# A change to a kernel

A Trainium2 kernel in raw Bass. Each change is traced through the code before it is run; then its result is given, and at the end why.

## The inputs

From the reference program:

~~~python
kernel_name = 'mk_xattn_ffn_d1_seqx_r4_282c24'
~~~

The reference program's inputs, by name, type and shape:

~~~text
x: float32 [32, 256, 256]
ctx_1024: float32 [32, 120, 256]
L0_xattn_Wq: float32 [256, 256]
L0_xattn_Wk: float32 [256, 256]
L0_xattn_Wv: float32 [256, 256]
L0_xattn_Wp: float32 [256, 256]
L0_xattn_bp: float32 [256]
L0_ffn_norm_weight: float32 [256]
L0_ffn_router_weight: float32 [16, 256]
L0_ffn_router_bias: float32 [16]
L0_ffn_fc1_weight: float32 [16, 1024, 256]
L0_ffn_fc1_bias: float32 [16, 1024]
L0_ffn_fc2_weight: float32 [16, 256, 1024]
L0_ffn_fc2_bias: float32 [16, 256]
~~~

## The kernel

This version passes the check below. Parts that the changes do not touch are left out, as marked.

~~~python
import concourse.bass as bass
from concourse import mybir
from contextlib import ExitStack
FP32 = mybir.dt.float32
FP32R = mybir.dt.float32r
BF16 = mybir.dt.bfloat16
FP16 = mybir.dt.float16
I32 = mybir.dt.int32
U32 = mybir.dt.uint32
ALU = mybir.AluOpType
ACT = mybir.ActivationFunctionType
AX = mybir.AxisListType
P = 128
B, S, D = 32, 256, 256
M = 120
H, DH = 16, 16
KD = D // P
TB = S // P
# ... lines 19 to 25 left out
CT = N // NC
TC = NT // NC
GT = CAP // P
GROUPS = ((0, 2), (2, 4), (4, 8), (8, 12), (12, 16))
SA, SB = 32, 16
EPS = 1e-5
SCALE = DH ** -0.5
HP = P // 2
HN, HALVES, HE = 4, 2, 2
MAX_ROW = 3
NQ = TB * HN
# ... lines 37 to 43 stand in the diff
BASE = 3
FIRST_W1, FIRST_W2, SECOND_W1 = 3, 8, 20
FE = 2
# ... lines 47 to 51 left out
def attention_phase(nc, ctx, sem, bank, ident, L, search_tiles, search_consts, x, ctxT, wq, wk, wv, wp, bp, nw, rw, rb, out, xn_table):
    def sb(name, shape, dt):
        return ctx.enter_context(nc.sbuf_tensor(name, shape, dt))
# ... lines 55 to 58 left out
    nw_sb = sb("nw_sb", [P, KD], FP32)
    rw_sb = sb("rw_sb", [P, KD, E], FP32)
# ... lines 61 to 64 left out
    ones = sb("ones", [HALVES, H * M], FP32)
    X = pair("X", [P, TB, D], FP32)
    XB = pair("XB", [P, TB, D], FP32)
    CTX = pair("CTX", [P, KD, M], FP32)
    bn1, mv1, rstd1 = pair("bn1", [P, TB, 6], FP32), pair("mv1", [P, TB, 2], FP32), pair("rstd1", [P, TB], FP32)
    ve1 = pair("ve1", [P, TB], FP32)
# ... lines 71 to 77 stand in the diff
    NM = pair("NM", [P, TB, H], FP32)
    NMT = sb("NMT", [H, S], FP32R)
    PT = pair("PT", [P, H, S], FP32)
    PVS = sb("PVS", [P, 2, 2 * S], FP32)
    OC, RC, RR = (sb(n, [P, KD, S], FP32) for n in ("OC", "RC", "RR"))
    OT = pair("OT", [P, KD, S], FP32)
    X1 = pair("X1", [P, TB, D], FP32)
    bn2, mv2, rstd2 = pair("bn2", [P, TB, 6], FP32), pair("mv2", [P, TB, 2], FP32), pair("rstd2", [P, TB], FP32)
    ve2 = pair("ve2", [P, TB], FP32)
    XN2 = pair("XN2", [P, TB, D], FP32)
    XN2T = pair("XN2T", [P, KD, S], FP32)
# ... lines 89 to 93 left out
    def score_bank(b, n):
        return bank[0:2] if known(b) and b == B - 1 and n % 2 else bank[2:4]
    pv_bank = [bank[4], bank[6]]
    value_bank, proj_bank = bank[4], bank[4]
    xn_bank, max_bank, logit_bank = bank[5], bank[5], bank[5]
    key_bank = bank[6]
# ... lines 100 to 105 stand in the diff
    qx_moved = [sem(f"qx_moved{u}") for u in range(2)]
# ... lines 107 to 113 stand in the diff
    xn_ready, xb_ready = sem("xn_ready"), sem("xb_ready")
    xnT_done, xnT_ready = sem("xnT_done"), sem("xnT_ready")
    q_done, qh_ready, ql_ready = sem("q_done"), sem("qh_ready"), sem("ql_ready")
    k_done, kh_ready, kl_ready = sem("k_done"), sem("kh_ready"), sem("kl_ready")
    v_done, va_ready = sem("v_done"), sem("va_ready")
    smax_done, max_ready = sem("smax_done"), sem("max_ready")
    nmT_done, nmT_ready = sem("nmT_done"), sem("nmT_ready")
    score_done, exp_ready = sem("score_done"), sem("exp_ready")
    pv_done, pvs0_ready, pvs1_ready = sem("pv_done"), sem("pvs0_ready"), sem("pvs1_ready")
    rr_ready, oT_ready = sem("rr_ready"), sem("oT_ready")
    proj_done, x1_ready = sem("proj_done"), sem("x1_ready")
    stats2_a, stats2_ready = sem("stats2_a"), sem("stats2_ready")
    ve2_ready, rstd2_ready = sem("ve2_ready"), sem("rstd2_ready")
    xn2_ready = sem("xn2_ready")
    xn2T_done, xn2T_ready = sem("xn2T_done"), sem("xn2T_ready")
# ... lines 129 to 134 stand in the diff
    def known(b):
        return isinstance(b, int)
    def batch(i, c, off):
        b, j = 2 * i + c - off, i + (c - off) // 2
        return b, (c - off) % 2, j, not known(b) or 0 <= b < B
    def run(eng, step, first, last):
        lo = last + 2 + (last + 2) % 2
        hi = (B + first) // 2 * 2
        for s in range(first, lo):
            step(s // 2, s % 2)
        with eng.Fori(lo // 2, hi // 2) as i:
            step(i, 0)
# ... lines 147 to 152 stand in the diff
        def load_x(b, u):
            sp.dma_start(X[u][:, :, :], x[bass.ds(b, 1), :, :].rearrange("o (t p) d -> p (o t) d", p=P)) \
                .then_inc(x_loaded[u], 16)
        def load_ctx(b, u):
            sp.dma_start(CTX[u][:, :, :], ctxT[bass.ds(b, 1), :, :].rearrange("o (k p) m -> p (o k) m", p=P)) \
# ... lines 158 to 160 left out
        for t, w, loaded in ((wk_sb, wk, wk_loaded), (wq_sb, wq, w_loaded), (wv_sb, wv, w_loaded), (wp_sb, wp, w_loaded)):
            sp.dma_start(t[:, :, :], w.rearrange("(k p) c -> p k c", p=P)).then_inc(loaded, 16)
        sp.dma_start(bp_sb[:, :], bp.rearrange("(o d) -> o d", o=1).to_broadcast([P, D])).then_inc(w_loaded, 16)
        load_x(1, 1)
        load_ctx(1, 1)
        sp.dma_start(nw_sb[:, :], nw).then_inc(w_loaded, 16)
# ... lines 167 to 173 stand in the diff
        def hold(s, value):
            wait(sp, s, value)
            if not known(value):
                sp.sem_inc(sp_passed, 1)
        def step(i, c):
# ... lines 179 to 227 stand in the diff
                    hold(v_done, b - 1)
                    hold(k_done, b - 1)
                    load_ctx(b, u)
            def store_x1():
                b, u, j, live = batch(i, c, 2)
                if live:
                    hold(x1_ready, b + 1)
                    sp.dma_start(out[bass.ds(b, 1), :, :].rearrange("o (t p) d -> p (o t) d", p=P),
                                 X1[u][:, :, :]).then_inc(x1_stored[u], 16)
            def store_xn2():
                b, u, j, live = batch(i, c, 4)
                if live:
# ... lines 240 to 259 stand in the diff
            sp.wait_ge(xn2_stored[u], 16 * (B // 2))
    @block.gpsimd
    def _(pool):
# ... lines 263 to 272 left out
        def step(i, c):
            def deviations(off, mv, ve, rstd, scale, add, stats_ready, ve_ready, rstd_ready):
                b, u, j, live = batch(i, c, off)
                if live:
                    pool.wait_ge(stats_ready, b + 1)
                    pool.sem_inc(pool_passed, 1)
                    pool.tensor_scalar(ve[u][:, :], mv[u][:, :, 1], scale, add, ALU.mult, ALU.add).then_inc(ve_ready, 1)
                    pool.wait_ge(ve_ready, b + 1)
                    pool.tensor_tensor(rstd[u][:, :], ve[u][:, :], minus_half[:, :], ALU.pow).then_inc(rstd_ready, 1)
            def normalise(src, mv, rstd, dst, ready):
                pool.sem_inc(pool_passed, 1)
                for t in range(TB):
                    ins = pool.tensor_scalar(dst[:, t, :], src[:, t, :], mv[:, t, 0:1], rstd[:, t:t + 1],
                                             ALU.subtract, ALU.mult)
                ins.then_inc(ready, 1)
            def attended():
# ... lines 289 to 295 stand in the diff
                b, u, j, live = batch(i, c, -2)
                if live:
                    wait(pool, xnT_done, b - 1)
                    pool.wait_ge(rstd1_ready, b + 1)
                    normalise(X[u], mv1[u], rstd1[u], XN[u], xn_ready)
            def rows2():
                b, u, j, live = batch(i, c, 2)
                if live and not (known(b) and b == B - 1):
                    wait(pool, xn2T_done, b - 1)
                    wait(pool, xn2_stored[u], 16 * j)
# ... lines 306 to 327 stand in the diff
        act.wait_ge(pool_const, NCONST)
        act.activation(warm[:, :], minus_half[:, 0:1], ACT.Exp)
        def step(i, c):
            def exp(k):
                b, u, j, live = batch(i, c, 0)
                if live:
                    act.wait_ge(score_done, HN * b + k // 2 + 1)
                    wait(act, pv_done, HN * (b - 2) + k // 2 + 1)
                    act.activation(PT[u][0:M, HE * k:HE * (k + 1), :], score_bank(b, k // 2)[k % 2][0:M, :], ACT.Exp, scale=SCALE) \
                        .then_inc(exp_ready, 1)
            def keep_pv(half, ready):
# ... lines 339 to 346 stand in the diff
                if live:
                    act.wait_ge(xnT_done, b + 1)
                    wait(act, q_done, b - 1)
                    act.activation(XNT[u][:, :, :], xn_bank[:, :], ACT.Copy).then_inc(xnT_ready, 1)
            def maxima():
                b, u, j, live = batch(i, c, -1)
                if live:
                    act.wait_ge(nmT_done, b + 1)
                    before = batch(i, c, 0)
# ... lines 356 to 361 stand in the diff
                    act.wait_ge(q_done, b + 1)
                    before = batch(i, c, -1)
# ... lines 364 to 369 stand in the diff
                    act.wait_ge(v_done, b + 1)
                    wait(act, pv_done, HN * (b - 1))
                    act.activation(VA[u][0:M, :, :, 0], value_bank[0:M, 0:D], ACT.Copy).then_inc(va_ready, 1)
            def keys():
                b, u, j, live = batch(i, c, -2)
                if live:
# ... lines 376 to 387 stand in the diff
                    act.wait_ge(xn2T_done, b + 1)
                    wait(act, logit_done, b - 1)
                    if known(b) and b == 0:
                        act.wait_ge(w_loaded, 16 * 7)
# ... lines 392 to 425 stand in the diff
                    dve.bn_stats(bn[:, t, :], src[:, t, :]).then_inc(stats_a, 1)
                dve.wait_ge(stats_a, t0)
                dve.sem_inc(dve_passed, 1)
                for t in range(TB):
                    ins = dve.bn_aggr(mv[:, t, :], bn[:, t, :])
                ins.then_inc(ready, 1)
# ... lines 432 to 439 stand in the diff
                b, u, j, live = batch(i, c, -2)
                if live:
                    dve.wait_ge(qh_ready, b + 1)
                    before = batch(i, c, -1)
                    if before[3]:
                        dve.wait_ge(qx_moved[before[1]], 16 * 4 * (before[2] + 1))
                    dve.tensor_tensor(QL[:, :, :], query_bank[:, :].rearrange("p (e q) -> p e q", q=S),
                                      QH[:, :, :].bitcast(FP32), ALU.subtract).then_inc(ql_ready, 1)
            def rows():
                b, u, j, live = batch(i, c, -3)
                if live:
                    dve.wait_ge(x_loaded[u], 16 * (j + 1))
                    statistics(X[u], bn1[u], mv1[u], TB * (b + 1), stats1_a, stats1_ready)
            def keep_logits():
                b, u, j, live = batch(i, c, 4)
                if live:
                    dve.wait_ge(logit_done, b + 1)
                    dve.tensor_tensor(L[:, bass.ds(TB * b, TB), :],
                                      logit_bank[:, 0:TB * E].rearrange("p (t e) -> p t e", e=E),
                                      rb_sb[:, :].rearrange("p (o e) -> p o e", o=1).to_broadcast([P, TB, E]),
                                      ALU.add).then_inc(logit_ready, 1)
            def low_keys():
                b, u, j, live = batch(i, c, -3)
                if live:
# ... lines 464 to 475 stand in the diff
                    t, n = q // HN, q % HN
                    dve.wait_ge(smax_done, NQ * b + q + 1)
                    if q == 0:
                        wait(dve, nmT_done, b - 1)
                    dve.tensor_reduce(NM[u][:, t, :].rearrange("p (f n e) -> p n e f", n=HN, e=HE)[:, n, :, :],
                                      smax_bank[q % 2][:, 0:4 * M].rearrange("p (e f m) -> p e f m", f=HALVES, m=M),
                                      axis=AX.X, op=ALU.max, negate=True).then_inc(max_ready, 1)
            def residual():
                b, u, j, live = batch(i, c, 1)
                if live:
                    dve.wait_ge(proj_done, b + 1)
                    dve.wait_ge(xb_ready, b + 1)
                    wait(dve, x1_stored[u], 16 * j)
                    wait(dve, xn2_ready, b - 1)
                    dve.tensor_tensor(X1[u][:, :, :], proj_bank[:, :].rearrange("p (t d) -> p t d", d=D), XB[u][:, :, :],
                                      ALU.add).then_inc(x1_ready, 1)
                    dve.wait_ge(x1_ready, b + 1)
                    statistics(X1[u], bn2[u], mv2[u], TB * (b + 1), stats2_a, stats2_ready)
            def last_rows():
                u, j = (B - 1) % 2, (B - 1) // 2
                dve.wait_ge(rstd2_ready, B)
                dve.wait_ge(xn2_ready, B - 1)
                dve.wait_ge(xn2T_done, B - 2)
# ... lines 499 to 507 left out
            def row_maxima(lo, hi):
                dve.tensor_reduce(mx[:, lo:hi, 0], L[:, lo:hi, :], axis=AX.X, op=ALU.max).then_inc(mx_ready, 1)
            def odd_logits():
                x = LT[:, 0:HT].bitcast(U32)
                dve.wait_ge(lt_ready, 1)
                dve.tensor_scalar(not_sign.bitcast(U32), x, 31, 1, ALU.logical_shift_right, ALU.bitwise_xor).then_inc(odd_ready, 1)
                dve.tensor_scalar(even.bitcast(U32), x, 1, 1, ALU.logical_shift_right, ALU.logical_shift_left).then_inc(odd_ready, 1)
                dve.wait_ge(odd_ready, 2)
# ... lines 516 to 527 stand in the diff
            if last == 4:
                turn_logits(B, EARLY, TC)
                row_maxima(TB * (B - 1), TB * B)
                dve.wait_ge(lt_done, 2)
# ... lines 532 to 545 stand in the diff
    def _(pe):
        pe.wait_ge(pool_const, 2)
        pe.wait_ge(wk_loaded, 16)
        def step(i, c):
            def transpose_rows(dst, src, done):
                for k in range(KD):
# ... lines 552 to 555 left out
            def keys():
                b, u, j, live = batch(i, c, -3)
                if live:
                    pe.wait_ge(ctx_loaded[u], 16 * (j + 1))
                    if known(b) and b < 3:
                        wait(pe, kl_ready, b)
                    else:
                        pe.wait_ge(pvs1_ready, b - 2)
                    for e in range(HE):
                        for k in range(KD):
                            ins = pe.matmul(key_bank[:, e * M:(e + 1) * M], wk_sb[:, k, e * P:(e + 1) * P], CTX[u][:, k, :],
                                            start=k == 0, stop=k == KD - 1)
                    ins.then_inc(k_done, 1)
            def rows():
                b, u, j, live = batch(i, c, -2)
                if live:
                    pe.wait_ge(xn_ready, b + 1)
                    if known(b) and b < 2:
                        wait(pe, xnT_ready, b)
                    elif known(b) and b < 6:
                        pe.wait_ge(nmT_ready, b - 1)
                    else:
                        pe.wait_ge(logit_ready, b - 5)
                    transpose_rows(xn_bank, XN[u], xnT_done)
            def queries():
                b, u, j, live = batch(i, c, -2)
                if live:
                    if known(b) and b == 0:
                        pe.wait_ge(w_loaded, 16 * 7)
                    pe.wait_ge(xnT_ready, b + 1)
                    if known(b) and b < 5:
                        wait(pe, ql_ready, b)
                    else:
                        pe.wait_ge(xn2T_ready, b - 4)
                    for e in range(HE):
                        for k in range(KD):
                            ins = pe.matmul(query_bank[:, e * S:(e + 1) * S], wq_sb[:, k, e * P:(e + 1) * P], XNT[u][:, k, :],
                                            start=k == 0, stop=k == KD - 1)
                    ins.then_inc(q_done, 1)
            def values():
                b, u, j, live = batch(i, c, -2)
                if live:
                    pe.wait_ge(ctx_loaded[u], 16 * (j + 1))
                    if known(b) and b < 2:
                        wait(pe, va_ready, b)
                    elif known(b) and b == 2:
                        pe.wait_ge(pvs0_ready, 1)
                    else:
                        pe.wait_ge(x1_ready, b - 2)
                    for k in range(KD):
                        ins = pe.matmul(value_bank[0:M, 0:D], CTX[u][:, k, :], wv_sb[:, k, :], start=k == 0, stop=k == KD - 1)
                    ins.then_inc(v_done, 1)
            def max_scores(q):
                b, u, j, live = batch(i, c, -1)
                if live:
                    t, n = q // HN, q % HN
# ... lines 612 to 618 stand in the diff
                        ins = pe.matmul(smax_bank[q % 2][:, e * 2 * M:(e + 1) * 2 * M], QX[u][:, HE * n + e, t * P:(t + 1) * P],
                                        KX[u][:, n, :, e, :], start=True, stop=True)
                    ins.then_inc(smax_done, 1)
            def maxima():
                b, u, j, live = batch(i, c, -1)
                if live:
                    pe.wait_ge(max_ready, NQ * (b + 1))
                    if known(b) and b + 1 >= B:
                        pe.wait_ge(logit_ready, b - 4)
                    else:
                        pe.wait_ge(xnT_ready, b + 2)
                    for t in range(TB):
                        ins = pe.transpose(max_bank[0:H, t * P:(t + 1) * P], NM[u][:, t, :], ident[:, :])
                    ins.then_inc(nmT_done, 1)
            def scores(n, off):
                b, u, j, live = batch(i, c, off)
                if live:
                    if n == 0:
                        pe.wait_ge(max_moved[u], 16 * (j + 1))
                    wait(pe, exp_ready, H // HE * b + 2 * (n - (n > 0 and known(b) and b == B - 1)))
                    for e in range(HE):
                        for f in range(HALVES):
                            own = slice(HP * f, HP * (f + 1))
                            ins = pe.matmul(score_bank(b, n)[f][0:M, e * S:(e + 1) * S], KX[u][own, n, f, e, :],
                                            QX[u][own, HE * n + e, :], start=True, stop=True)
                    ins.then_inc(score_done, 1)
            def weigh(k, off):
                b, u, j, live = batch(i, c, off)
                if live:
                    if k == 0:
                        if known(b) and b + 1 >= B:
                            pe.wait_ge(va_ready, b + 1)
                            pe.wait_ge(x1_ready, b - 1)
                        else:
                            pe.wait_ge(va_ready, b + 2)
                    if k == 2:
                        if known(b) and b + 2 >= B:
                            pe.wait_ge(pvs1_ready, b)
                        else:
                            pe.wait_ge(kl_ready, b + 3)
                    pe.wait_ge(exp_ready, H // HE * b + 2 * (k + 1))
# ... lines 660 to 664 left out
            def project():
                b, u, j, live = batch(i, c, 1)
                if live:
                    pe.wait_ge(oT_ready, b + 1)
                    if known(b) and b + 1 >= B:
                        pe.wait_ge(x1_ready, b)
                    else:
                        pe.wait_ge(pvs0_ready, b + 2)
# ... lines 673 to 677 left out
            def rows2():
                b, u, j, live = batch(i, c, 3)
                if live:
                    pe.wait_ge(xn2_ready, b + 1)
                    if known(b) and b + 4 >= B:
                        pe.wait_ge(ql_ready, B)
                        pe.wait_ge(xn2T_ready, b)
                    else:
                        pe.wait_ge(ql_ready, b + 5)
                    transpose_rows(xn2_bank, XN2[u], xn2T_done)
# ... lines 688 to 692 left out
            def keep_clock(times):
                for _ in range(times):
                    pe.matmul(bank[3][:, 0:HALVES * M], QX[0][:, 0, 0:P], KX[0][:, 0, :, 0, :], start=True, stop=True)
            def router_logits():
                b, u, j, live = batch(i, c, 3)
                if live:
                    pe.wait_ge(xn2T_ready, b + 1)
                    if known(b) and b + 4 >= B:
                        pe.wait_ge(nmT_ready, B)
                        pe.wait_ge(logit_ready, b)
                    else:
                        pe.wait_ge(nmT_ready, b + 5)
                    for t in range(TB):
                        for k in range(KD):
                            ins = pe.matmul(logit_bank[:, t * E:(t + 1) * E], XN2T[u][:, k, t * P:(t + 1) * P], rw_sb[:, k, :],
# ... lines 708 to 715 stand in the diff
            max_scores(0)
            scores(2, 0)
# ... lines 718 to 724 left out
            max_scores(5)
            rows()
# ... lines 727 to 739 stand in the diff
            values()
            scores(1, -1)
# ... lines 742 to 761 left out
def sum_experts(eng, tree, src, ready):
    for k, dst in enumerate(tree):
        w = E >> (k + 1)
        if k:
            eng.wait_ge(ready, k)
        eng.tensor_tensor(dst[:, :, :], src[:, :, 0:w], src[:, :, w:2 * w], ALU.add).then_inc(ready, 1)
        src = dst
def routed_phase(nc, ctx, sem, bank, ident, L, search_tiles, search_consts, slot_table, first_ranks, xn_table, w1T, b1, w2T, b2, nw, out):
    def sb(name, shape, dt):
        return ctx.enter_context(nc.sbuf_tensor(name, shape, dt))
# ... lines 772 to 790 left out
    rows2 = sb("rows2", [P, 2, GT, 2 * P], FP32)
    RI = pair("RI", [P, GT], I32)
    FR, first_place = pair("FR", [P, GT, P], FP32), pair("first_place", [P, GT], FP32)
    before = sb("before", [P, GT, P], FP16)
# ... lines 795 to 867 left out
    pool_passed, dve_passed = sem("pool_passed_e"), sem("dve_passed_e")
    block = ctx.enter_context(nc.Block())
    @block.sync
    def _(sp):
# ... lines 872 to 879 left out
        def load_b(e, u, first=False):
            if not first:
                sp.wait_ge(y0_ready, e)
            sp.dma_start(B2[u][:, :], b2[bass.ds(e, 1), :].to_broadcast([P, D])).then_inc(b2_loaded[u], 16)
# ... lines 884 to 896 left out
        rows = table_rows.rearrange("p j s q -> p (j s q)")
        for e in (2, 0, 1, 3):
            sp.dma_start(slot_table.rearrange("(e c j) w -> e c (j w)", e=E, c=NC)[e], rows[e:P:E, :]).then_inc(early_stored, 16)
# ... lines 900 to 917 left out
    def _(pool):
        def lookup(dst, table, rows, done, gs=range(GT)):
            for g in gs:
                pool.indirect_dma_start(out=dst[:, g, :], out_offset=None, in_=table,
                                        in_offset=bass.IndirectOffsetOnAxis(ap=rows[:, g:g + 1], axis=0)).then_inc(done, 16)
        def ranks(i, u):
            e = 2 * i + u
            pool.wait_ge(ri_ready, e - 1)
            pool.sem_inc(pool_passed, 1)
            lookup(RK[u], slot_table, RI[u], ranked[u])
        def gather(i, u):
# ... lines 929 to 931 left out
            pool.sem_inc(pool_passed, 1)
            lookup(XG[u], xn_table, II[u], gathered[u])
        def add_up(i, u, first):
# ... lines 935 to 938 left out
            pool.sem_inc(pool_passed, 1)
# ... lines 940 to 952 left out
        pool.tensor_tensor(expl, L[:, :, :], mx[:, :, :].to_broadcast([P, NT, E]), ALU.subtract).then_inc(lx_ready, 1)
# ... lines 954 to 956 left out
        pool.tensor_tensor(W1L[:, :, :], W1[:, :, :], W1H[:, :, :].bitcast(FP32), ALU.subtract).then_inc(w1l_ready, 2)
        pool.wait_ge(w2h_ready, 1)
        pool.tensor_tensor(W2L[:, :, :], W2[:, :, :], W2H[:, :, :].bitcast(FP32), ALU.subtract).then_inc(w2l_ready, 1)
        pool.wait_ge(w1h_ready, 4)
        for k in range(KD):
            pool.tensor_tensor(W1_1[:, 1, k, :, :], W1[:, k, :].rearrange("p (f c) -> p f c", c=P),
                               W1_1[:, 0, k, :, :].bitcast(FP32), ALU.subtract).then_inc(w1l_ready, 1)
# ... lines 964 to 1017 left out
        for g in range(GT):
# ... lines 1019 to 1021 left out
            pool.indirect_dma_start(out=out, in_=C[1][:, g, :], in_offset=None, compute_op=ALU.add,
                                    out_offset=bass.IndirectOffsetOnAxis(ap=IO[1][:, g:g + 1], axis=0)).then_inc(added, 16)
        pool.wait_ge(added, 16 * GT * E)
    @block.vector
    def _(dve):
# ... lines 1027 to 1031 left out
        def decide(turn, r, alone=False):
            m = 3 * ROUNDS * turn + (BASE + 3 * r)
            own = slice(0 if alone else HT, CT)
# ... lines 1035 to 1068 left out
        dve.sem_inc(count_ready, 1)
# ... lines 1070 to 1072 left out
        dve.tensor_scalar(need[:, 4:5], need[:, 2:3], need[:, 0:1], float(CAP), ALU.subtract, ALU.add).then_inc(need_ready, 1)
# ... lines 1074 to 1098 left out
        def gate_values():
# ... lines 1100 to 1107 left out
            dve.tensor_reduce(gate_total[:, :, 0], taken, axis=AX.X, op=ALU.add).then_inc(gate_step, 1)
# ... lines 1109 to 1118 left out
        def next_rows(e, u):
            dve.tensor_copy(RI[u][:, :], row_of[:, bass.ds(e + 2, 1), :].rearrange("p o r -> p (o r)")).then_inc(ri_ready, 1)
# ... lines 1121 to 1131 left out
        def pick(e, u, src, at):
# ... lines 1133 to 1137 left out
            dve.tensor_copy(all_gates[:, bass.ds(e, 1), :].rearrange("p o r -> p (o r)"), G[u][:, :]).then_inc(gate_found, 1)
# ... lines 1139 to 1146 left out
        def find(i, u, r):
            if r == 0:
                dve.wait_ge(ranked[u], 16 * GT * i)
                dve.sem_inc(dve_passed, 1)
# ... lines 1151 to 1155 left out
        def find_gates(i, u):
            e = 2 * i + u
            dve.wait_ge(ranked[u], 16 * GT * i)
            dve.sem_inc(dve_passed, 1)
# ... lines 1160 to 1163 left out
        def split_1(e, half):
            fs = slice(F // 2 * half, F // 2 * (half + 1))
            dve.wait_ge(w1h_ready, 2 * e + half + 1)
            dve.wait_ge(h_done, KF * e - KF // 2 * (1 - half))
            dve.tensor_tensor(W1L[:, :, fs], W1[:, :, fs], W1H[:, :, fs].bitcast(FP32), ALU.subtract).then_inc(w1l_ready, 1)
        def split_2(e):
            dve.wait_ge(w2h_ready, e + 1)
            dve.wait_ge(y_done, e)
            dve.tensor_tensor(W2L[:, :, :], W2[:, :, :], W2H[:, :, :].bitcast(FP32), ALU.subtract).then_inc(w2l_ready, 1)
# ... lines 1173 to 1183 left out
        def low(i, u, f):
            e = 2 * i + u
            dve.wait_ge(hh_ready, KF * e + (f + 1))
            dve.tensor_tensor(HL[u][:, f, :], HF[f % 4], HH[u][:, f, :].bitcast(FP32), ALU.subtract).then_inc(hl_ready, 1)
# ... lines 1188 to 1193 left out
        def contributions(i, u, first=False):
# ... lines 1195 to 1200 left out
            dve.tensor_copy(GK[u][:, :], all_gates[:, bass.ds(e, 1), :].rearrange("p o g -> p (o g)")).then_inc(gk_ready, 1)
# ... lines 1202 to 1247 left out
        dve.sem_inc(y0_ready, 1)
# ... lines 1249 to 1301 left out
        for g in range(GT):
            dve.wait_ge(last_done, g + 1)
            dve.tensor_tensor(Y0[:, g, :], last_bank[g][:, 0:D], B2[1][:, :], ALU.add).then_inc(last_ready, 1)
# ... lines 1305 to 1307 left out
    def _(act):
        def split_1(e, half):
            fs = slice(F // 2 * half, F // 2 * (half + 1))
            act.wait_ge(w1_loaded, 16 * (e + 1))
            act.wait_ge(h_done, KF * e - KF // 2 * (1 - half))
            act.activation(W1H[:, :, fs], W1[:, :, fs], ACT.Copy).then_inc(w1h_ready, 1)
        def split_2(e):
            act.wait_ge(w2_loaded, 16 * (e + 1))
            act.wait_ge(y_done, e)
            act.activation(W2H[:, :, :], W2[:, :, :], ACT.Copy).then_inc(w2h_ready, 1)
        def gelu(i, u, f):
# ... lines 1319 to 1322 left out
            act.activation(HF[f % 4], h_bank[f % 4][:, :], ACT.Gelu, bias=B1[:, bass.ds(KF * e + f, 1)]).then_inc(hf_ready, 1)
        def high(i, u, f):
            e = 2 * i + u
            act.wait_ge(hf_ready, KF * e + (f + 1))
            act.activation(HH[u][:, f, :], HF[f % 4], ACT.Copy).then_inc(hh_ready, 1)
# ... lines 1328 to 1343 left out
        for r in range(ALONE, 30):
            signs(r)
            if FIRST_W1 <= r < FIRST_W1 + 4:
                k, half = (r - FIRST_W1) // 2, (r - FIRST_W1) % 2
# ... lines 1348 to 1360 left out
            if SECOND_W1 <= r < SECOND_W1 + 4:
                k, half = (r - SECOND_W1) // 2, (r - SECOND_W1) % 2
# ... lines 1363 to 1404 left out
    def _(pe):
# ... lines 1406 to 1471 left out
        def keep_clock(times):
            for _ in range(times):
                pe.matmul(first_ends_bank[:, :], ones16[:, :], spread[:, 8:16, :, :].rearrange("p e c j -> p (e c j)"), start=True, stop=True)
# ... lines 1475 to 1520 left out
def program(nc, x, ctxT, wq, wk, wv, wp, bp, nw, rw, rb, w1T, b1, w2T, b2, out):
# ... lines 1522 to 1524 left out
    with ExitStack() as ctx:
        def sem(name):
            return ctx.enter_context(nc.semaphore(name))
        bank = [ctx.enter_context(nc.psum_tensor(f"bank{n}", [P, 512], FP32)) for n in range(8)]
# ... lines 1529 to 1535 left out
        with ExitStack() as phase:
            attention_phase(nc, phase, sem, bank, ident, L, search_tiles, search_consts, x, ctxT, wq, wk, wv, wp, bp, nw, rw, rb, out, xn_table)
# ... lines 1538 to 1540 left out
def kernel(**inputs):
    import numpy as np
    import concourse.bacc as bacc
    from concourse.bass_utils import run_bass_kernel_spmd
    t = np.ascontiguousarray
    def by_head(w):
        return t(np.reshape(np.transpose(np.reshape(w, (D, HN, HALVES, HE, DH)), (0, 3, 2, 4, 1)), (D, D)))
    laid = {
        "x": t(inputs["x"]),
# ... lines 1550 to 1556 stand in the diff
        "w1T": t(np.transpose(inputs["L0_ffn_fc1_weight"], (0, 2, 1))),
        "b1": t(np.transpose(np.reshape(inputs["L0_ffn_fc1_bias"], (E * KF, P)))),
        "w2T": t(np.transpose(inputs["L0_ffn_fc2_weight"], (0, 2, 1))),
        "b2": t(inputs["L0_ffn_fc2_bias"]),
# ... lines 1561 to 1564 left out
    out = nc.dram_tensor("out_dram", (B, S, D), FP32, kind="ExternalOutput").ap()
# ... lines 1566 to 1568 left out
~~~

## The check

Each version is built for the chip and then run in the instruction-level simulator with its race detector on. The run must end, and the outputs must be finite and agree with the reference within bounds. A version can fail by a data race, a semaphore race, a deadlock, NaN or inf, wrong values, a read of memory that it has not written, or a refusal by the build. The simulator fills memory that was never written with NaN and refuses most reads of bytes that still belong to an earlier tile.

## Change 1, to the kernel above

~~~diff
--- before.py
+++ after.py
@@ -37,7 +37,7 @@
 NCONST = 7
 GMAX = float(CAP) - 0.5
 ROUNDS = 8
-CLOCK = (8, 24, 20)
+CLOCK = 32
 ALONE = 2
 HT = CT // 2
 SMAX = GMAX - NC * HT / 2
@@ -71,7 +71,7 @@
     XN = pair("XN", [P, TB, D], FP32)
     XNT = pair("XNT", [P, KD, S], FP32)
     QH, QL = sb("QH", [P, HE, S], FP32R), sb("QL", [P, HE, S], FP32R)
-    KH, KL = sb("KH", [P, HALVES, HE, M], FP32R), sb("KL", [P, HALVES, HE, M], FP32R)
+    KH, KL = sb("KH", [P, HE, M], FP32R), sb("KL", [P, HE, M], FP32R)
     QX = pair("QX", [P, HN * HE, S], FP32R)
     KX = pair("KX", [P, HN, HALVES, HE, M], FP32R)
     VA = pair("VA", [P, H, DH, 2], FP32)
@@ -100,6 +100,7 @@
     query_bank, xn2_bank = bank[7], bank[7]
     wk_loaded, w_loaded = sem("wk_loaded"), sem("w_loaded")
     x_loaded = [sem(f"x_loaded{u}") for u in range(2)]
+    xb_loaded = [sem(f"xb_loaded{u}") for u in range(2)]
     ctx_loaded = [sem(f"ctx_loaded{u}") for u in range(2)]
     x1_stored = [sem(f"x1_stored{u}") for u in range(2)]
     xn2_stored = [sem(f"xn2_stored{u}") for u in range(2)]
@@ -107,7 +108,7 @@
     kx_moved = [sem(f"kx_moved{u}") for u in range(2)]
     max_moved = [sem(f"max_moved{u}") for u in range(2)]
     ones_moved = sem("ones_moved")
-    oc_moved, rc_moved = sem("oc_moved"), sem("rc_moved")
+    oc_moved, rc_moved = sem("oc_moved"), [sem(f"rc_moved{g}") for g in range(KD)]
     pool_const, dve_const, search_const = sem("pool_const"), sem("dve_const"), sem("search_const")
     stats1_a, stats1_ready = sem("stats1_a"), sem("stats1_ready")
     ve1_ready, rstd1_ready = sem("ve1_ready"), sem("rstd1_ready")
@@ -129,6 +130,7 @@
     logit_done, logit_ready = sem("logit_done"), sem("logit_ready")
     lp_ready, lt_done, lt_ready, mx_ready, odd_ready = (sem(n) for n in ("lp_ready", "lt_done", "lt_ready", "mx_ready", "odd_ready"))
     pool_passed, dve_passed, sp_passed = sem("pool_passed"), sem("dve_passed"), sem("sp_passed")
+    CONSTS = 2
     def wait(eng, s, value):
         if not isinstance(value, int) or value > 0:
             eng.wait_ge(s, value)
@@ -147,6 +149,9 @@
             step(i, 1)
         for s in range(hi, B + last):
             step(s // 2, s % 2)
+    def move_queries(eng, u, term, part):
+        eng.dma_start(QX[u][term:P:4, :, :].bitcast(FP32).rearrange("p (n e) q -> p n (e q)", e=HE),
+                      part[:, :, :].bitcast(FP32).rearrange("p e q -> p (e q)")).then_inc(qx_moved[u], 16)
     block = ctx.enter_context(nc.Block())
     @block.sync
     def _(sp):
@@ -167,7 +172,7 @@
         sp.dma_start(rw_sb[:, :, :], rw.rearrange("(k p) e -> p k e", p=P)).then_inc(w_loaded, 16)
         sp.dma_start(rb_sb[:, :], rb.rearrange("(o d) -> o d", o=1).to_broadcast([P, E])).then_inc(w_loaded, 16)
         sp.wait_ge(pool_const, NCONST)
-        sp.wait_ge(dve_const, 6)
+        sp.wait_ge(dve_const, CONSTS)
         for u in range(2):
             sp.dma_start(KX[u][MAX_ROW:P:HP, :, :, :, :].bitcast(FP32).rearrange("p n f e m -> p (n f e m)"), ones[:, :]) \
                 .then_inc(ones_moved, 16)
@@ -179,49 +184,49 @@
             def attended():
                 b, u, j, live = batch(i, c, 0)
                 if live:
-                    hold(pvs0_ready, b + 1)
                     hold(pvs1_ready, b + 1)
                     hold(oT_ready, b)
-                    sp.dma_start(OC[:, :, :].rearrange("p g q -> p (g q)"), PVS[0:P:2, :, :]).then_inc(oc_moved, 16)
-            def row_sums():
+                    for g in range(KD):
+                        sp.dma_start(OC[:, g, :], PVS[0:P:2, g, :]).then_inc(oc_moved, 16)
+            def row_sums(g):
                 b, u, j, live = batch(i, c, 0)
                 if live:
-                    hold(pvs0_ready, b + 1)
-                    hold(pvs1_ready, b + 1)
+                    hold([pvs0_ready, pvs1_ready][g], b + 1)
                     hold(rr_ready, KD * b)
-                    sp.dma_start(RC[:, :, :].rearrange("p g q -> p (g q)"), PVS[1:P:2, :, :]).then_inc(rc_moved, 16)
-            def maxima():
-                b, u, j, live = batch(i, c, -1)
-                if live:
-                    hold(nmT_ready, b + 1)
-                    sp.dma_start(QX[u][MAX_ROW:P:HP, :, :].bitcast(FP32), NMT[:, :].bitcast(FP32)).then_inc(max_moved[u], 16)
+                    sp.dma_start(RC[:, g, :], PVS[1:P:2, g, :]).then_inc(rc_moved[g], 16)
             def clear_maxima():
                 b, u, j, live = batch(i, c, -2)
                 if live:
                     hold(score_done, HN * (b - 1))
-                    if known(b) and b < 2:
-                        hold(dve_const, 6)
                     sp.dma_start(QX[u][MAX_ROW:P:HP, :, :].bitcast(FP32), no_max[:, :]).then_inc(qx_moved[u], 16)
-            def queries(term, part, ready):
+            def low_queries():
+                b, u, j, live = batch(i, c, -2)
+                if live:
+                    hold(ql_ready, b + 1)
+                    hold(score_done, HN * (b - 1))
+                    move_queries(sp, u, 1, QL)
+            def keys(term, part, ready):
                 b, u, j, live = batch(i, c, -2)
                 if live:
                     hold(ready, b + 1)
                     hold(score_done, HN * (b - 1))
-                    sp.dma_start(QX[u][term:P:4, :, :].bitcast(FP32).rearrange("p (n e) q -> p n (e q)", e=HE),
-                                 part[:, :, :].bitcast(FP32).rearrange("p e q -> p (e q)")).then_inc(qx_moved[u], 16)
-            def keys(term, part, ready):
-                b, u, j, live = batch(i, c, -2)
-                if live:
-                    hold(ready, b + 1)
-                    hold(score_done, HN * (b - 1))
-                    sp.dma_start(KX[u][term:P:4, :, :, :, :].bitcast(FP32).rearrange("p n f e m -> p n (f e m)"),
-                                 part[:, :, :, :].bitcast(FP32).rearrange("p f e m -> p (f e m)")).then_inc(kx_moved[u], 16)
+                    if known(b) and b == 0:
+                        hold(dve_const, CONSTS)
+                    for f in range(HALVES):
+                        sp.dma_start(KX[u][HP * f + term:HP * (f + 1):4, :, f, :, :].bitcast(FP32).rearrange("p n e m -> p n (e m)"),
+                                     part[HP * f:HP * (f + 1), :, :].bitcast(FP32).rearrange("p e m -> p (e m)")) \
+                            .then_inc(kx_moved[u], 16)
             def rows():
                 b, u, j, live = batch(i, c, -3)
                 if live and not (known(b) and b < 2):
                     hold(xn_ready, b - 1)
-                    hold(xb_ready, b - 1)
                     load_x(b, u)
+            def residual():
+                b, u, j, live = batch(i, c, 0)
+                if live:
+                    hold(x1_ready, b - 1)
+                    sp.dma_start(XB[u][:, :, :], x[bass.ds(b, 1), :, :].rearrange("o (t p) d -> p (o t) d", p=P)) \
+                        .then_inc(xb_loaded[u], 16)
             def context():
                 b, u, j, live = batch(i, c, -3)
                 if live and not (known(b) and b < 2):
@@ -240,20 +245,19 @@
                     hold(xn2_ready, b + 1)
                     sp.dma_start(xn_table.rearrange("(p t) d -> p t d", t=NT)[:, bass.ds(TB * b, TB), :],
                                  XN2[u][:, :, :]).then_inc(xn2_stored[u], 16)
+            rows()
+            residual()
+            row_sums(0)
             keys(2, KL, kl_ready)
             keys(0, KH, kh_ready)
             store_xn2()
             keys(1, KH, kh_ready)
-            row_sums()
+            row_sums(1)
             context()
             store_x1()
             clear_maxima()
-            maxima()
-            rows()
-            queries(2, QH, qh_ready)
-            queries(0, QH, qh_ready)
-            queries(1, QL, ql_ready)
             attended()
+            low_queries()
         run(sp, step, -3, 4)
         for u in range(2):
             sp.wait_ge(x1_stored[u], 16 * (B // 2))
@@ -289,7 +293,7 @@
                 b, u, j, live = batch(i, c, 1)
                 if live:
                     pool.wait_ge(rr_ready, KD * (b + 1))
-                    pool.wait_ge(oc_moved, 16 * (b + 1))
+                    pool.wait_ge(oc_moved, 16 * KD * (b + 1))
                     wait(pool, proj_done, b - 1)
                     pool.tensor_tensor(OT[u][:, :, :], OC[:, :, :], RR[:, :, :], ALU.mult).then_inc(oT_ready, 1)
             def rows1():
@@ -306,22 +310,28 @@
                     pool.wait_ge(rstd2_ready, b + 1)
                     normalise(X1[u], mv2[u], rstd2[u], XN2[u], xn2_ready)
             def residual():
-                b, u, j, live = batch(i, c, -1)
+                b, u, j, live = batch(i, c, 0)
                 if live:
                     if known(b) and b == 0:
                         pool.wait_ge(w_loaded, 16 * 7)
-                    wait(pool, x1_ready, b - 1)
-                    pool.tensor_tensor(XB[u][:, :, :], X[u][:, :, :],
+                    pool.wait_ge(xb_loaded[u], 16 * (j + 1))
+                    pool.tensor_tensor(XB[u][:, :, :], XB[u][:, :, :],
                                        bp_sb[:, :].rearrange("p (o d) -> p o d", o=1).to_broadcast([P, TB, D]),
                                        ALU.add).then_inc(xb_ready, 1)
+            def deviations2(off):
+                deviations(off, mv2, ve2, rstd2, 1.0 + EPS, EPS * EPS, stats2_ready, ve2_ready, rstd2_ready)
+            last = 2 * i + c - (B - 1) if known(i) else -B
             deviations(-2, mv1, ve1, rstd1, 1.0, EPS, stats1_ready, ve1_ready, rstd1_ready)
             rows1()
             attended()
+            if last == 1:
+                deviations2(2)
             residual()
             rows2()
-            if known(i) and 2 * i + c == B - 1:
+            if last == 0:
                 search_constants(pool, search_const, *search_consts)
-            deviations(1, mv2, ve2, rstd2, 1.0 + EPS, EPS * EPS, stats2_ready, ve2_ready, rstd2_ready)
+            else:
+                deviations2(1)
         run(pool, step, -2, 2)
     @block.scalar
     def _(act):
@@ -339,8 +349,8 @@
                 b, u, j, live = batch(i, c, 0)
                 if live:
                     act.wait_ge(pv_done, HN * b + 2 * (half + 1))
-                    wait(act, oc_moved, 16 * b)
-                    wait(act, rc_moved, 16 * b)
+                    wait(act, oc_moved, 16 * KD * b)
+                    wait(act, rc_moved[half], 16 * b)
                     act.activation(PVS[:, half, :], pv_bank[half][:, :], ACT.Copy).then_inc(ready, 1)
             def rows():
                 b, u, j, live = batch(i, c, -2)
@@ -356,6 +366,8 @@
                     if before[3]:
                         act.wait_ge(max_moved[before[1]], 16 * (before[2] + 1))
                     act.activation(NMT[:, :], max_bank[0:H, 0:S], ACT.Copy).then_inc(nmT_ready, 1)
+                    act.wait_ge(nmT_ready, b + 1)
+                    act.dma_start(QX[u][MAX_ROW:P:HP, :, :].bitcast(FP32), NMT[:, :].bitcast(FP32)).then_inc(max_moved[u], 16)
             def queries():
                 b, u, j, live = batch(i, c, -2)
                 if live:
@@ -364,6 +376,12 @@
                     if before[3]:
                         act.wait_ge(qx_moved[before[1]], 16 * 4 * (before[2] + 1))
                     act.activation(QH[:, :, :], query_bank[:, :], ACT.Copy).then_inc(qh_ready, 1)
+            def move_high():
+                b, u, j, live = batch(i, c, -2)
+                if live:
+                    act.wait_ge(qh_ready, b + 1)
+                    move_queries(act, u, 2, QH)
+                    move_queries(act, u, 0, QH)
             def values():
                 b, u, j, live = batch(i, c, -1)
                 if live:
@@ -376,12 +394,8 @@
                     act.wait_ge(k_done, b + 1)
                     before = batch(i, c, -1)
                     if before[3]:
-                        act.wait_ge(kx_moved[before[1]], 16 * 3 * (before[2] + 1))
-                    if known(b) and b == 0:
-                        act.wait_ge(dve_const, 6)
-                    for f in range(HALVES):
-                        ins = act.activation(KH[HP * f:HP * (f + 1), f, :, :], key_bank[HP * f:HP * (f + 1), 0:HE * M], ACT.Copy)
-                    ins.then_inc(kh_ready, 1)
+                        act.wait_ge(kx_moved[before[1]], 16 * 6 * (before[2] + 1))
+                    act.activation(KH[:, :, :], key_bank[:, 0:HE * M], ACT.Copy).then_inc(kh_ready, 1)
             def rows2():
                 b, u, j, live = batch(i, c, 3)
                 if live:
@@ -392,34 +406,32 @@
                     for k in range(KD):
                         ins = act.activation(XN2T[u][:, k, :], xn2_bank[:, k * S:(k + 1) * S], ACT.Copy, scale=nw_sb[:, k:k + 1])
                     ins.then_inc(xn2T_ready, 1)
-            keys()
             exp(0)
             exp(1)
             values()
+            keys()
             exp(2)
             exp(3)
+            rows2()
             exp(4)
             exp(5)
             keep_pv(0, pvs0_ready)
             exp(6)
             exp(7)
-            rows2()
+            rows()
             if known(i) and 2 * i + c == B + 2:
                 act.wait_ge(lt_done, 1)
                 act.activation(LT[:, 0:P * 4], logits_t[0][:, :], ACT.Copy).then_inc(lt_ready, 1)
                 act.activation(LT[:, P * 4:P * EARLY], logits_t[1][:, 0:P * (EARLY - 4)], ACT.Copy).then_inc(lt_ready, 1)
             keep_pv(1, pvs1_ready)
-            rows()
+            queries()
             maxima()
-            queries()
+            move_high()
         run(act, step, -2, 3)
     @block.vector
     def _(dve):
         for u in range(2):
-            dve.memset(QX[u][:, :, :].bitcast(FP32), 0.0).then_inc(dve_const, 1)
             dve.memset(KX[u][:, :, :, :, :].bitcast(FP32), 0.0).then_inc(dve_const, 1)
-        dve.memset(KH[:, :, :, :].bitcast(FP32), 0.0).then_inc(dve_const, 1)
-        dve.memset(KL[:, :, :, :].bitcast(FP32), 0.0).then_inc(dve_const, 1)
         def step(i, c):
             def statistics(src, bn, mv, t0, stats_a, ready):
                 for t in range(TB):
@@ -432,8 +444,9 @@
             def row_sums(g):
                 b, u, j, live = batch(i, c, 0)
                 if live:
+                    dve.wait_ge(rc_moved[g], 16 * (b + 1))
                     if g == 0:
-                        dve.wait_ge(rc_moved, 16 * (b + 1))
+                        dve.sem_inc(dve_passed, 1)
                         wait(dve, oT_ready, b)
                     dve.reciprocal(RR[:, g, :], RC[:, g, :]).then_inc(rr_ready, 1)
             def low_queries():
@@ -464,12 +477,9 @@
                     dve.wait_ge(kh_ready, b + 1)
                     before = batch(i, c, -2)
                     if before[3]:
-                        dve.wait_ge(kx_moved[before[1]], 16 * 3 * (before[2] + 1))
-                    for f in range(HALVES):
-                        own = slice(HP * f, HP * (f + 1))
-                        ins = dve.tensor_tensor(KL[own, f, :, :], key_bank[own, 0:HE * M].rearrange("p (e m) -> p e m", m=M),
-                                                KH[own, f, :, :].bitcast(FP32), ALU.subtract)
-                    ins.then_inc(kl_ready, 1)
+                        dve.wait_ge(kx_moved[before[1]], 16 * 6 * (before[2] + 1))
+                    dve.tensor_tensor(KL[:, :, :], key_bank[:, 0:HE * M].rearrange("p (e m) -> p e m", m=M),
+                                      KH[:, :, :].bitcast(FP32), ALU.subtract).then_inc(kl_ready, 1)
             def row_max(q):
                 b, u, j, live = batch(i, c, -1)
                 if live:
@@ -516,12 +526,14 @@
                 dve.tensor_tensor(odd.bitcast(U32), even.bitcast(U32), not_sign.bitcast(U32), ALU.bitwise_or).then_inc(odd_ready, 1)
             last = 2 * i + c - (B - 1) if known(i) else -B
             if last == 2:
+                keep_logits()
                 last_rows()
             for q in range(4):
                 row_max(q)
             if last == 4:
                 odd_logits()
-            keep_logits()
+            if last != 2:
+                keep_logits()
             if last == 3:
                 turn_logits(B - 1, 0, EARLY)
                 row_maxima(0, TB * (B - 1))
@@ -532,14 +544,14 @@
                 dve.tensor_copy(LT[:, P * EARLY:CT], logits_t[1][:, P * (EARLY - 4):P * 4]).then_inc(lt_ready, 1)
             for q in range(4, NQ):
                 row_max(q)
+            rows()
+            row_sums(0)
+            low_queries()
             if last != 0:
                 residual()
-            row_sums(0)
-            low_queries()
             row_sums(1)
             if last == 0:
                 residual()
-            rows()
             low_keys()
         run(dve, step, -3, 4)
     @block.tensor
@@ -612,7 +624,7 @@
                     if q == 0:
                         if known(b) and b == 0:
                             pe.wait_ge(ones_moved, 32)
-                        pe.wait_ge(kx_moved[u], 16 * 3 * (j + 1))
+                        pe.wait_ge(kx_moved[u], 16 * 6 * (j + 1))
                         pe.wait_ge(qx_moved[u], 16 * 4 * (j + 1))
                     wait(pe, max_ready, NQ * b + q - 1)
                     for e in range(HE):
@@ -708,8 +720,6 @@
                                             start=k == 0, stop=k == KD - 1)
                     ins.then_inc(logit_done, 1)
             last = 2 * i + c - (B - 1) if known(i) else -B
-            if last == 3:
-                keep_clock(CLOCK[2])
             rows2()
             if last == 3:
                 turn_logits(1, 0, EARLY)
@@ -727,13 +737,11 @@
             weigh(3, 0)
             max_scores(6)
             max_scores(7)
-            if last == 0:
-                keep_clock(CLOCK[0])
+            queries()
+            maxima()
             if last == 1:
-                keep_clock(CLOCK[1])
+                keep_clock(CLOCK)
             project()
-            maxima()
-            queries()
             router_logits()
             keys()
             scores(0, -1)
@@ -1550,7 +1558,7 @@
         "ctxT": t(np.transpose(inputs["ctx_1024"], (0, 2, 1))),
         "wq": by_head(inputs["L0_xattn_Wq"]), "wk": by_head(inputs["L0_xattn_Wk"]),
         "wv": t(inputs["L0_xattn_Wv"]),
-        "wp": t(np.reshape(np.transpose(np.reshape(inputs["L0_xattn_Wp"], (2, KD, 4, DH, D)), (1, 2, 3, 0, 4)), (D, D))),
+        "wp": t(np.reshape(np.transpose(np.reshape(inputs["L0_xattn_Wp"], (KD, 2, 4, DH, D)), (0, 2, 3, 1, 4)), (D, D))),
         "bp": t(inputs["L0_xattn_bp"]),
         "nw": t(np.transpose(np.reshape(inputs["L0_ffn_norm_weight"], (KD, P)))),
         "rw": t(np.transpose(inputs["L0_ffn_router_weight"])), "rb": t(inputs["L0_ffn_router_bias"]),
~~~

### Trace

1. Hunks in order.
   - `CLOCK` becomes 32.
   - `KH`, `KL` shrink from `[P, HALVES, HE, M]` to `[P, HE, M]`.
   - New semaphores `xb_loaded[u]`; `rc_moved` becomes one per `g`.
   - `CONSTS = 2`; helper `move_queries`.
   - The SP start waits for `dve_const` 2.
   - SP: `attended` as two DMAs per batch, `row_sums(g)`, `maxima` removed, `low_queries`, `keys` as two DMAs per term into `KX`, `rows` without the `xb_ready` hold, new `residual` loading `XB`, new step order.
   - Pool: `oc_moved` count doubled, in-place `XB`, `deviations2` order near the end.
   - ACT: `oc_moved`/`rc_moved` waits, `max_moved` DMA, `move_high`, `KH` in one instruction, new order.
   - DVE: memsets of `QX`, `KH`, `KL` removed; `rc_moved[g]`; `KL` in one instruction; new order.
   - PE: `kx_moved` count 6 per batch, `queries` and `maxima` before `project`, fewer clock matmuls.
   - Host: `wp` permutation changed.

2. Key moves. Does the new destination match its source? `KX[u][HP*f+term:HP*(f+1):4, :, f, :, :]` names 16 partitions, 4 values of n and 240 elements. The source `part[HP*f:HP*(f+1), :, :]` has 64 partitions of 240, and 64 = 16*4. Three terms of two DMAs give 6*16 = 96 per batch of one parity, which equals `16 * 6 * (j + 1)` at j = 0. The other half of `KX` for each f, apart from its row of `ones` (partition 67 or 3), stays zero from the kept `KX` memset, ordered by `sp.wait_ge(dve_const, CONSTS)`. `KH` and `KL` are now wholly written by their single instructions, so their memsets are not missed.

3. Query side. Who writes every partition of `QX[u]`? `move_queries` writes `QX[u][term:P:4, :, :]` for term 2, 0 (ACT queue) and 1 (SP queue): partitions 0, 1, 2 modulo 4, 96 partitions in all. `clear_maxima` and the ACT maxima DMA write `QX[u][MAX_ROW:P:HP, :, :]`, with start 3 and step 64: partitions 3 and 67 only. Partitions 7, 11, ..., 63 and 71, ..., 127 receive nothing from these. Before the change, `dve.memset(QX[u][:, :, :].bitcast(FP32), 0.0)` covered them, and that line is deleted.

4. Are those partitions read? `max_scores` takes `QX[u][:, HE * n + e, t * P:(t + 1) * P]`, all 128 partitions, as stationary operand. The moving operand is `KX[u][:, n, :, e, :]`, also all 128. At b = 0, q = 0 the waits are `ones_moved` 32, `kx_moved[0]` 96 and `qx_moved[0]` 64. The 64 is met by two high moves, one low move and `clear_maxima`, so PE proceeds. Contraction row 7 multiplies unwritten `QX` by the zero in `KX`. The simulator fills unwritten memory with NaN, and NaN times zero is NaN, so every score becomes NaN. `scores` reads `QX[u][own, ...]` over 64 partitions with the same holes.

5. Could an unseen writer fill the holes? The Pool constant lines 263 to 272 are left out and unchanged. `NCONST = 7` is unchanged too. The former DVE memset covered all of `QX`, and no printed line or new semaphore gives it a replacement writer. A Pool write there would have overlapped the old DVE memset. The printed evidence leaves the 30 partitions unwritten in both `QX` buffers.

6. Does anything stop the run earlier? Query moves first. At middle step s = 10, ACT `move_high` handles b = 12 and overwrites parity 0, last read by scores of b = 10. ACT has passed `exp(6)`, which waits `score_done` at 4*10+4 = 44 = `HN * (b - 1)`. That closes the missing explicit wait. `low_queries` and `clear_maxima` hold the same 44.

7. Maxima from the ACT queue. `act.wait_ge(nmT_ready, b + 1)` stands between the copy and its DMA. The earlier clear of the same two rows is complete because the PE max matmuls waited for `qx_moved`, and the maxima depend on them. The next `NMT` write waits for `max_moved` of the preceding batch. This closes.

8. Row sums and outputs. `attended` holds only `pvs1_ready`. ACT writes half 0 before half 1, and the Trainium skill calls the ScalarE queue strict FIFO with increments at completion, so half 0 is covered. `OC` gains 32 per batch; ACT waits for `16 * KD * b` and Pool for `16 * KD * (b + 1)`. The next batch's two DMAs cannot be issued until PVS is rewritten, so the count cannot be mixed. `rc_moved[g]` gains 16 per batch and guards its own half of `RC`; the reload holds `rr_ready` at 2b.

9. Layout of `OC`. Source partition p of half g holds 512 values and lands at partitions 2p+s, slot g. Previously it was 2p+g, slot s. The host permutation moves the first reshape axis from half-inside-partition to the KD slot, `(0, 2, 3, 1, 4)`. These agree.

10. Residual. SP loads `XB[u]` for b at step b after `x1_ready` b-1, so batch b-2 has consumed it. Pool waits `xb_loaded[u]` at 16(j+1), then adds in place and raises `xb_ready`; DVE waits for b+1. X reload after `xn_ready` also follows the statistics, because normalisation depends on them. At `last == 0` Pool skips batch 30's deviations and runs `deviations2(2)` at step 32, before `rows2` needs them. At that step `deviations2(1)` serves batch 31. No count is lost.

11. Cycles. At step s, PE `queries` for s+2 needs `xnT_ready` s+3 from ACT `rows`. That follows `exp(7)`, whose scores PE already issued, and PE `rows` stands before `queries`. PE `maxima` needs the same value. ACT `queries` needs `q_done`, with PE already past the last `weigh`. DVE `low_queries` then lets SP make the low move, needed by PE at s+1. No cycle appears. On ACT, `keys` for s+2 uses `k_done` produced at PE step s-1.

12. Weighing. The ordering, counts and layout traced above close. The removed `QX` memset leaves 15 partitions per half unwritten, read from the first score matmul on every schedule. In raw Bass these bytes belong to `QX` itself, so no earlier tile is involved; the fill value enters the PE and spreads through maxima, exp and output. The forecast is NaN on the way. The never-written read is its cause and the nearest alternative label.

Verdict before the run: it produces NaN or inf (chance of passing: 6 in 100).

### Result

The version read memory that it had not written, or went out of bounds.

~~~text
RuntimeError: Attempt to read data for sbuf tensor QX0 (id: 50) accessed memory that's partially uninitialized
~~~

## Trying a fix

Steps 3 to 5 found this: `QX0` is the first `QX` buffer, whose 30 never-written partitions the score matmuls read. A repair must zero both buffers, raise `CONSTS` to 4, and order the zeroing before the moves, now also on the ACT queue.

~~~diff
--- before.py
+++ after.py
@@ -131,5 +131,5 @@
     lp_ready, lt_done, lt_ready, mx_ready, odd_ready = (sem(n) for n in ("lp_ready", "lt_done", "lt_ready", "mx_ready", "odd_ready"))
     pool_passed, dve_passed, sp_passed = sem("pool_passed"), sem("dve_passed"), sem("sp_passed")
-    CONSTS = 2
+    CONSTS = 4
     def wait(eng, s, value):
         if not isinstance(value, int) or value > 0:
@@ -381,4 +381,6 @@
                 if live:
                     act.wait_ge(qh_ready, b + 1)
+                    if known(b) and b == 0:
+                        act.wait_ge(dve_const, CONSTS)
                     move_queries(act, u, 2, QH)
                     move_queries(act, u, 0, QH)
@@ -432,4 +434,5 @@
     def _(dve):
         for u in range(2):
+            dve.memset(QX[u][:, :, :].bitcast(FP32), 0.0).then_inc(dve_const, 1)
             dve.memset(KX[u][:, :, :, :, :].bitcast(FP32), 0.0).then_inc(dve_const, 1)
         def step(i, c):
~~~

The four memsets give `dve_const` exactly 4. SP waits for it before its steps, ACT before its first query move, so neither queue can lose data under a late memset, and PE follows through `qx_moved`. The memsets wait for nothing, so no cycle arises. The remaining risk is a fault that the stop hid, in the reordered steps or in the new queue of the maxima; the counts traced there close. Chance of passing: 83 in 100.

The patched version passed the check.

The pass confirms that zeroed `QX` rows end the refusal and that the reordered steps hold in the simulator; the patched version was not run on a chip. The patch cures the fault and gives up only the removal of the two `QX` memsets. The word "must" in the try is too strong: any finite write to the 30 partitions of both buffers, ordered before the reads and not landing over moved data, would also end the refusal, with a `CONSTS` that fits it. No run tested the ACT wait alone: DVE's in-order queue and the chain from `stats1_ready` to `qh_ready` may already order those moves, so its need is not proven.

## Why change 1 failed

The deciding rule comes from the check: a matmul operand may not include bytes that were never written, even where the other operand is zero.

Before the change the `QX` memsets met it. Every query move and the maxima then went out from SP, behind `sp.wait_ge(dve_const, 6)`, so the zeros were in place first.

On a chip the holes meet `KX` rows zeroed by the kept memset, so finite leftovers would add nothing, while a leftover NaN or inf would spoil the scores. What SBUF would hold there is unknown, so harm is unclear; not run.

The trace in hindsight. The forecast missed the reported failure but reached the true cause. Steps 3 and 4 decided it with their partition count.

Step 4 is false at "so every score becomes NaN", and step 12 at "the fill value enters the PE and spreads": the simulator refused the read, so no score came from it. Step 12 itself called the never-written read the cause, yet ranked NaN first.

Step 8 is false where it says that `attended` holds only `pvs1_ready`: the code also has `hold(oT_ready, b)`. `pvs1_ready` is the only hold in `attended` on the `PVS` writes, so the step's conclusion about half 0 is not affected.

Step 5 rested on left-out Pool lines; the message settles that nothing there had filled all of `QX0` before the read. Step 11 rested partly on left-out lines of the PE order. The failing run settles nothing in steps 6 to 11; the patched version passing with those lines supports them in the simulator.

To carry over. When a change removes a memset of a buffer that other writers fill in parts, add up the bytes the remaining writers cover and compare them with the full range each instruction reads. A zero in the other operand does not excuse a never-written row in this check, and the refusal comes at the read, before any NaN spreads.
